# A change to a kernel

A Trainium2 kernel in raw Bass. Each change is traced through the code before it is run; then its result is given, and at the end why.

## The inputs

From the reference program:

~~~python
kernel_name = 'mk_conv_seq_d2_conv_nchw512_r2_78c13a'
~~~

The reference program's inputs, by name, type and shape:

~~~text
x: float32 [2, 256, 32, 32]
L0_conv_bn1_g: float32 [256]
L0_conv_bn1_b: float32 [256]
L0_conv_bn2_g: float32 [256]
L0_conv_bn2_b: float32 [256]
L0_conv_qw: float32 [8, 32, 32]
L0_conv_kw: float32 [8, 32, 32]
L0_conv_vw: float32 [8, 32, 32]
L0_conv_out_w: float32 [256, 256]
L0_conv_out_b: float32 [256]
L0_conv_off_dw_w: float32 [32, 1, 6, 6]
L0_conv_off_dw_b: float32 [32]
L0_conv_off_pw_w: float32 [2, 32]
L0_conv_cpb_w1: float32 [2, 64]
L0_conv_cpb_b1: float32 [64]
L0_conv_cpb_w2: float32 [64, 64]
L0_conv_cpb_b2: float32 [64]
L0_conv_cpb_w3: float32 [64, 1]
L0_conv_cpb_b3: float32 [1]
L0_conv_mlp_w1: float32 [1024, 256]
L0_conv_mlp_b1: float32 [1024]
L0_conv_mlp_w2: float32 [256, 1024]
L0_conv_mlp_b2: float32 [256]
L1_conv_W_qkv: float32 [256, 768]
L1_conv_b_qkv: float32 [768]
L1_conv_W_out: float32 [256, 256]
L1_conv_b_out: float32 [256]
~~~

## The kernel

This version passes the check below. Parts that the changes do not touch are left out, as marked.

~~~python
import concourse.bass as bass
from concourse import mybir
from contextlib import ExitStack
import numpy as np
P = 128
B, C, H, W = 2, 256, 32, 32
N = H * W
CT = C // P
T = B * CT
NH, D = 8, 32
G = B * NH
HP = P // D
KD = 8
J = KD * KD
FT = 4 * C // P
TAPS, STRIDE = 6, 4
PADW, PADR = W + 2, 36
CH = 64
HALF = N // 2
NK = N // P
# ... lines 21 to 32 stand in the diff
WS_POOL = 4
UNITS = 2 * NK
# ... lines 35 to 41 stand in the diff
NVEC = _at
def build(nc, d, out):
    fp32, bf16, fp16, fp32r = mybir.dt.float32, mybir.dt.bfloat16, mybir.dt.float16, mybir.dt.float32r
    i32 = mybir.dt.int32
    ALU, ACT, AX = mybir.AluOpType, mybir.ActivationFunctionType, mybir.AxisListType
    ctx = ExitStack()
    with ctx:
        def sb(name, shape, dt=fp32):
            return ctx.enter_context(nc.sbuf_tensor(name, shape, dt))
        def sem(name):
            return ctx.enter_context(nc.semaphore(name))
# ... lines 53 to 59 stand in the diff
        ident = sb("ident", [P, P])
        gridj = sb("gridj", [2 * G, J])
        gridq = sb("gridq", [2 * G, W])
        X = sb("X", [P, T, N])
        XN = sb("XN", [P, T, N])
        qpad = sb("qpad", [P, T * PADR + 4, PADW])
        qw = sb("qw", [P, CT, P])
        kw = sb("kw", [P, CT, P])
        vw = sb("vw", [P, CT, P])
        outw = sb("outw", [P, CT, C])
        m1 = sb("m1", [P, CT, 4 * C])
        m2 = sb("m2", [P, FT, C])
        late = qpad[:, :, :].rearrange("p a b -> p (a b)")
# ... lines 73 to 76 left out
        conv = sb("conv", [P, T * 9, KD])
        gel = sb("gel", [P, T * 9, KD])
        pwl = sb("pwl", [P, T, 2, G])
        off = sb("off", [2 * G, J])
# ... lines 81 to 105 stand in the diff
        smax, ssum, srec = ([sb(f"{n}{i}", [P, NK]) for i in range(2)] for n in ("smax", "ssum", "srec"))
        pos = BT[0:2 * G, 0:4, :].rearrange("p a b -> p (a b)")
        pp = BT[0:2 * G, 4:8, :].rearrange("p a b -> p (a b)")
        pn = BT[0:2 * G, 8:12, :].rearrange("p a b -> p (a b)")
        s3 = BT[0:2 * G, 12:16, :].rearrange("p a b -> p (a b)")
# ... lines 111 to 113 left out
        prob = [big[:, 10 + i // 2, HALF * (i % 2):HALF * (i % 2 + 1)] for i in range(4)]
        ao = big[:, 2:6, :]
        hm = big[:, 6:10, :].rearrange("p a b -> p (a b)").rearrange("p (f n) -> p f n", f=FT)
        spt = [qpad[:, :, :].rearrange("p a b -> p (a b)")[0:2 * G, N * a:N * (a + 1)].bitcast(bf16) for a in range(3)]
# ... lines 118 to 125 stand in the diff
            return vec[:, a:a + n]
        ld_vec, ld_bd, ld_w1, ld_late, ld_w2 = (sem(x) for x in ("ld_vec", "ld_bd", "ld_w1", "ld_late", "ld_w2"))
        ld_x = [sem(f"ld_x{b}") for b in range(B)]
        cleared = sem("cleared")
        dve_chain = sem("dve_chain")
        scales_ready, xn_ready, q_ready, q_saved = (sem(x) for x in ("scales_ready", "xn_ready", "q_ready", "q_saved"))
        xT_ready, xT_saved, conv_ready, gelu_ready = (sem(x) for x in ("xT_ready", "xT_saved", "conv_ready", "gelu_ready"))
        pwl_ready, pw_ready, off_ready, gxy_ready = (sem(x) for x in ("pwl_ready", "pw_ready", "off_ready", "gxy_ready"))
        grid_out, grid_in, w1p_ready, wl1_ready, wl1_saved = (sem(x) for x in ("grid_out", "grid_in", "w1p_ready", "wl1_ready", "wl1_saved"))
        pn_ready, ln_ready, sparts_ready, s_in = (sem(x) for x in ("pn_ready", "ln_ready", "sparts_ready", "s_in"))
        s_out = [sem(f"s_out{a}") for a in range(3)]
        ws_ready, kv_ready, kv_saved, k_ready, v_ready, k_saved, v_saved = (
# ... lines 138 to 145 stand in the diff
            sem(x) for x in ("shifted", "exped", "normed", "aT_ready", "aT_saved", "o_ready", "o_saved"))
        y_ready, x1_ready, xn2_ready, hid_ready, hid_saved, m_ready, x2_ready = (
            sem(x) for x in ("y_ready", "x1_ready", "xn2_ready", "hid_ready", "hid_saved", "m_ready", "x2_ready"))
        p_ready, f_hi, f_lo = (sem(x) for x in ("p_ready", "f_hi", "f_lo"))
        parts_out = [sem("parts_out0"), sem("parts_out1")]
        rec_done, qw_scaled, kv_cleared = sem("rec_done"), sem("qw_scaled"), sem("kv_cleared")
        vv_ready, vv_saved = sem("vv_ready"), sem("vv_saved")
        st_in = [sem("st_in0"), sem("st_in1")]
        sc_ready, mx_ready, pr_ready, pT_ready, pTh_ready, pTl_ready, oo_ready, oo_saved = (
            sem(x) for x in ("sc_ready", "mx_ready", "pr_ready", "pT_ready", "pTh_ready", "pTl_ready", "oo_ready", "oo_saved"))
        pF_ready, pFh_ready, pFl_ready = sem("pF_ready"), sem("pFh_ready"), sem("pFl_ready")
        v_done = sem("v_done")
        sums_column, o_sum, o_done = sem("sums_column"), sem("o_sum"), sem("o_done")
        rT_ready, rT_saved, fin_ready, fin_saved, stored = (
            sem(x) for x in ("rT_ready", "rT_saved", "fin_ready", "fin_saved", "stored"))
        V = big[:, 0:4, :].rearrange("p a b -> p (a b)").rearrange("p (n j d) -> p n j d", j=NK, n=G)
        V3 = BT[:, 0:13, :].rearrange("p a b -> p (a b)").bitcast(bf16)[:, 0:NK * G * VW].rearrange("p (n j w) -> p n j w", j=NK, n=G)
# ... lines 163 to 169 left out
        part = [[XN[:, 2 * i + a, :].bitcast(fp32r) for a in range(2)] for i in range(2)]
# ... lines 171 to 180 left out
        def _(sp):
            sp.dma_start(vec[:, :], d["vecs"]).then_inc(ld_vec, 16)
            for b in range(B):
                sp.dma_start(X[:, CT * b:CT * (b + 1), :], x_v[:, b]).then_inc(ld_x[b], 16)
            sp.dma_start(ident[:, :], d["ident"]).then_inc(ld_vec, 16)
            sp.dma_start(gridj[:, :], d["gridj"]).then_inc(ld_vec, 16)
            sp.dma_start(gridq[:, :], d["gridq"]).then_inc(ld_vec, 16)
            for h in range(2):
                sp.dma_start(w2[CH * h:CH * (h + 1), :], d["cw2"]).then_inc(ld_w2, 16)
            sp.dma_start(perm[:, :], d["perm"]).then_inc(ld_w2, 16)
            sp.wait_ge(cleared, 3)
            for w, src in ((qw, "qwT"), (kw, "kwT"), (vw, "vwT")):
                for h in range(HP):
                    sp.dma_start(w[D * h:D * (h + 1), :, D * h:D * (h + 1)],
                                 d[src].rearrange("(t h) c o -> h c t o", h=HP)[h]).then_inc(ld_bd, 16)
            sp.wait_ge(gxy_ready, 1)
            sp.dma_start(grid_d, gxy[:, :]).then_inc(grid_out, 16)
# ... lines 198 to 227 stand in the diff
            sp.wait_ge(wl1_saved, 1)
# ... lines 229 to 234 stand in the diff
                for a, ready in enumerate((f_hi, f_lo)):
                    sp.wait_ge(ready, n + 1)
                    sp.dma_start(dst[a, P * t:P * (t + 1), :], part[which][a].bitcast(fp32)).then_inc(parts_out[which], 16)
            def load_head(i, n):
# ... lines 239 to 258 left out
            for n in range(T):
                for hf in range(2):
                    sp.wait_ge(fin_saved, 2 * n + hf + 1)
                    sp.dma_start(out_v[:, n // CT, n % CT, HALF * hf:HALF * (hf + 1)],
                                 X[:, n, HALF * hf:HALF * (hf + 1)]).then_inc(stored, 16)
# ... lines 264 to 281 stand in the diff
                row = PADR * t + 1
                pool.tensor_copy(XN[:, t, :].rearrange("p (a b) -> p a b", b=W), qpad[:, row:row + H, 1:1 + W]).then_inc(q_copied, 1)
# ... lines 284 to 296 stand in the diff
                pool.tensor_tensor(pr, pr, srec[u % 2][:, :].unsqueeze(2).to_broadcast((P, NK, J)), ALU.mult).then_inc(normed, 1)
            pool.wait_ge(ld_late, 16 * 6)
            pool.tensor_scalar(wqkv[:, :, 0:C], wqkv[:, :, 0:C], SCALE, None, ALU.mult).then_inc(qw_scaled, 1)
            pool.tensor_scalar(v("bq", 0, CT), v("bq", 0, CT), SCALE, None, ALU.mult).then_inc(qw_scaled, 1)
            pool.wait_ge(aT_ready, G)
            pool.memset(V3[:, :, :, 3 * D:VW], 1.0 / PSCALE).then_inc(sums_column, 1)
            def low0T(u):
                pool.tensor_tensor(PTL[u % 2][:, 0:HALF], PF[u % 2], PTH[u % 2][:, 0:HALF], ALU.subtract).then_inc(pFl_ready, 1)
            def add_up(u, k):
                pool.wait_ge(oo_saved, UNITS * k + u + 3)
                pool.tensor_tensor(OS[u % 2], O3[u % 2][:, 0:D], O3[u % 2][:, D:2 * D], ALU.add).then_inc(o_sum, 1)
                pool.wait_ge(o_sum, UNITS * k + u + 1)
                pool.tensor_tensor(RES[:, u % NK, 2 * k + u // NK, :], OS[u % 2], O3[u % 2][:, 2 * D:3 * D], ALU.add).then_inc(o_done, 1)
# ... lines 310 to 314 left out
            with pool.Fori(0, G // 2) as k:
                for i in range(UNITS):
                    pool.wait_ge(pFh_ready, UNITS * k + i + 2)
                    low0T(i + 1)
                    if i >= 1:
                        add_up(i - 1, k)
# ... lines 321 to 327 stand in the diff
                act.wait_ge(ld_x[t // CT], 16)
                act.activation(XN[:, t, :], X[:, t, :], ACT.Identity, scale=sc[:, t % CT:t % CT + 1],
                               bias=v("bn1_b", t % CT)).then_inc(xn_ready, 1)
            for r in range(2 * T):
                act.wait_ge(xT_ready, r + 1)
                act.activation(xnT[:, r // 2, HALF * (r % 2):HALF * (r % 2 + 1)], bank(r), ACT.Identity).then_inc(xT_saved, 1)
            act.wait_ge(conv_ready, 1)
            act.activation(gel[:, :, :], conv[:, :, :], ACT.Gelu, bias=v("dw_b")).then_inc(gelu_ready, 1)
            act.wait_ge(pw_ready, 1)
            act.activation(off[:, :], ps[0:2 * G, 0:J], ACT.Tanh).then_inc(off_ready, 1)
            act.wait_ge(pn_ready, 1)
            act.activation(pp, pp, ACT.Ln, bias=1.0).then_inc(ln_ready, 1)
            act.wait_ge(pn_ready, 2)
            act.activation(pn, pn, ACT.Ln, bias=1.0).then_inc(ln_ready, 1)
            act.wait_ge(grid_in, 16)
            for i in range(NK + 1):
                dst, src, pixel = (hx[:, :], gb[:, 0, :], v("px")) if i == 0 else (wsm[:, i - 1, :], gb[:, 1, :], v("py", i - 1))
# ... lines 345 to 350 stand in the diff
            act.wait_ge(kv_cleared, 2)
            for h in range(HP):
                act.activation(ks[D * h:D * (h + 1), :, h, :], bank(2)[D * h:D * (h + 1), 0:T * J].rearrange("p (t j) -> p t j", t=T),
                               ACT.Identity, scale=SCALE).then_inc(k_saved, 1)
            act.wait_ge(v_ready, 1)
            for i in range(2):
                act.activation(vs[J * i:J * (i + 1), :, :, D * i:D * (i + 1)],
# ... lines 358 to 374 stand in the diff
                    act.activation(prob[u % 4], prob[u % 4], ACT.Exp).then_inc(exped, 1)
                if u >= 2:
                    e = u - 2
                    t, i = e // 4, e % 4
# ... lines 379 to 381 left out
                    act.activation(att[t % 2][:, :, :, P * i:P * (i + 1)], bank(2 + e % 2).rearrange("p (h c q) -> p h c q", h=2, c=2),
                                   ACT.Identity).then_inc(aT_saved, 1)
                    if i == 1 and t >= 1:
                        act.wait_ge(o_ready, t)
                        act.activation(ao[:, t - 1, :], bank(4 + 2 * ((t - 1) % 2), 2), ACT.Identity).then_inc(o_saved, 1)
            act.wait_ge(o_ready, T)
            act.activation(ao[:, T - 1, :], bank(4 + 2 * ((T - 1) % 2), 2), ACT.Identity).then_inc(o_saved, 1)
            for n in range(T):
                for ct in range(CT):
                    b, hf = n // 2, n % 2
                    act.wait_ge(x1_ready, CT * n + ct + 1)
                    act.activation(XN[:, CT * b + ct, HALF * hf:HALF * (hf + 1)], X[:, CT * b + ct, HALF * hf:HALF * (hf + 1)],
                                   ACT.Identity, scale=sc[:, CT + ct:CT + ct + 1], bias=v("bn2_b", ct)).then_inc(xn2_ready, 1)
            for n in range(T):
                for f in range(FT):
                    act.wait_ge(hid_ready, FT * n + f + 1)
                    act.activation(hm[:, f, :], bank(f % 4), ACT.Gelu, bias=v("mlp_b1", f)).then_inc(hid_saved, 1)
            act.wait_ge(qw_scaled, 2)
            for n in range(2 * T):
# ... lines 401 to 406 left out
                act.activation(part[i][0], bank(2 * i, 2), ACT.Identity, bias=v(("bq", "bk")[which], t % CT)).then_inc(f_hi, 1)
            def exps(u):
                act.activation(PR[u % 2], bank(2 * (u % 2), 2), ACT.Exp, bias=aneg[u % 2][:, :]).then_inc(pr_ready, 1)
            def full0(u):
                act.activation(PF[u % 2], bank(4), ACT.Copy, scale=PSCALE).then_inc(pF_ready, 1)
            def high1T(u):
                act.activation(PTH[u % 2][:, HALF:N], bank(5), ACT.Copy, scale=PSCALE).then_inc(pTh_ready, 1)
            def outputs(u, k):
# ... lines 415 to 417 left out
                act.activation(O3[u % 2], bank(6 + u % 2)[:, 0:3 * D], ACT.Copy, scale=arec[u % 2][:, :]).then_inc(oo_saved, 1)
# ... lines 419 to 438 left out
            for n in range(2 * T):
                act.wait_ge(rT_ready, n + 1)
                act.activation(rT[:, n // 2, HALF * (n % 2):HALF * (n % 2 + 1)], bank(n % 4), ACT.Identity).then_inc(rT_saved, 1)
        @block.vector
        def _(dve):
            chain = [0]
            def link(ins):
                chain[0] += 1
                ins.then_inc(dve_chain, 1)
                dve.wait_ge(dve_chain, chain[0])
# ... lines 449 to 455 stand in the diff
            link(dve.tensor_tensor(w1p[:, 2, :], w1r[:, :], w1p[:, 1, :], ALU.subtract))
            dve.tensor_copy(w1f[:, :, :], w1p[:, :, :]).then_inc(w1p_ready, 1)
            dve.wait_ge(cleared, 5)
            for h in range(HP):
                for t in range(T):
                    last = dve.tensor_copy(pwl[D * h:D * (h + 1), t, :, HP * t + h], vec[D * h:D * (h + 1), VEC["pw"][0]:VEC["pw"][0] + 2])
            last.then_inc(pwl_ready, 1)
            for r in range(2 * T):
                t, hf = r // 2, r % 2
                dve.wait_ge(q_ready, r + 1)
                row = PADR * t + 1 + (H // 2) * hf
                dve.tensor_copy(qpad[:, row:row + H // 2, 1:1 + W], bank(r).rearrange("p (a b) -> p a b", b=W)).then_inc(q_saved, 1)
            dve.wait_ge(q_saved, 2 * T)
            for tap in range(TAPS * TAPS):
                ky, kx = tap // TAPS, tap % TAPS
                src = qpad[:, ky:ky + STRIDE * (T * 9 - 1) + 1:STRIDE, kx:kx + STRIDE * (KD - 1) + 1:STRIDE]
                if tap == 0:
                    link(dve.tensor_scalar(conv[:, :, :], src, v("dw_w", 0), None, ALU.mult))
                else:
                    link(dve.scalar_tensor_tensor(conv[:, :, :], src, v("dw_w", tap), conv[:, :, :], ALU.mult, ALU.add))
            dve.sem_inc(conv_ready, 1)
            dve.wait_ge(off_ready, 1)
            link(dve.scalar_tensor_tensor(vpos[:, :], off[:, :], 4.0, gridj[:, :], ALU.mult, ALU.add))
            link(dve.tensor_scalar(npos[:, :], vpos[:, :], 2.0 / (KD - 1), -1.0, ALU.mult, ALU.add))
            link(dve.tensor_scalar(gxy[:, :], npos[:, :], 1.0, W / 2.0, ALU.add, ALU.mult))
            link(dve.tensor_scalar(gxy[:, :], gxy[:, :], -0.5, None, ALU.add))
            dve.sem_inc(gxy_ready, 1)
            shape = (2 * G, J, W)
            r3 = "p (j q) -> p j q"
            link(dve.tensor_tensor(pos.rearrange(r3, j=J), gridq[:, :].unsqueeze(1).to_broadcast(shape),
                                   npos[:, :].unsqueeze(2).to_broadcast(shape), ALU.subtract))
            dve.tensor_scalar(pp, pos, 0.0, None, ALU.max).then_inc(pn_ready, 1)
            dve.tensor_scalar(pn, pos, -1.0, 0.0, ALU.mult, ALU.max).then_inc(pn_ready, 1)
            link(dve.memset(w3s[:, :], 0.0))
            for h in range(2):
# ... lines 491 to 497 stand in the diff
            link(dve.tensor_tensor(pos, s3, spt[0], ALU.subtract))
            dve.tensor_copy(spt[1], pos).then_inc(sparts_ready, 1)
            dve.wait_ge(sparts_ready, 2)
            dve.tensor_tensor(spt[2], pos, spt[1], ALU.subtract).then_inc(sparts_ready, 1)
            dve.wait_ge(wl1_ready, 1)
            dve.tensor_copy(wl1[:, :, :], bank(0)[:, 0:4 * CH].rearrange("p (k c) -> p k c", k=4)).then_inc(wl1_saved, 1)
            dve.wait_ge(hat_ready, 1)
# ... lines 505 to 525 stand in the diff
                if u < G:
                    sim = bank(u % 2).rearrange("p (i j) -> p i j", j=J)
                    dve.wait_ge(qk_ready, u + 1)
                    dve.tensor_reduce(smax[u % 2][:, :], sim, AX.X, ALU.max).then_inc(max_found, 1)
                if u >= 1:
                    pr = prob[(u - 1) % 4].rearrange("p (i j) -> p i j", j=J)
                    dve.wait_ge(exped, u)
                    dve.tensor_reduce(ssum[(u - 1) % 2][:, :], pr, AX.X, ALU.add).then_inc(sum_found, 1)
                if u < G:
                    dve.wait_ge(max_found, u + 1)
                    dve.tensor_scalar(smax[u % 2][:, :], smax[u % 2][:, :], v("cb3"), None, ALU.add).then_inc(max_moved, 1)
# ... lines 537 to 541 left out
                if u < G:
# ... lines 543 to 545 left out
                    dve.scalar_tensor_tensor(prob[u % 4].rearrange("p (i j) -> p i j", j=J), sim, v("cb3"),
                                             smax[u % 2][:, :].unsqueeze(2).to_broadcast(shape), ALU.add, ALU.subtract).then_inc(shifted, 1)
            for n in range(T):
                b, hf = n // 2, n % 2
                for ct in range(CT):
# ... lines 551 to 553 left out
                    dve.scalar_tensor_tensor(xs, bank(r % 4), v("out_b", ct), xs, ALU.add, ALU.add).then_inc(x1_ready, 1)
            for n in range(T):
                b, hf = n // 2, n % 2
                for ct in range(CT):
# ... lines 558 to 561 left out
                    dve.scalar_tensor_tensor(xs, bank(4 + r % 4), v("mlp_b2", ct), xs, ALU.add, ALU.add).then_inc(x2_ready, 1)
            for n in range(2 * NK):
                b, jt = n // NK, n % NK
                dve.wait_ge(vv_ready, n + 1)
                dve.tensor_tensor(V[:, NH * b:NH * (b + 1), jt, :], bank(4 + n % 4)[:, 0:C].rearrange("p (n d) -> p n d", d=D),
                                  bv[:, :, :], ALU.add).then_inc(vv_saved, 1)
            def v_part(n, b):
# ... lines 569 to 575 left out
                elif n == 1:
                    ins = dve.scalar_tensor_tensor(vr, v0, 1.0 / PSCALE, v3[0], ALU.mult, ALU.subtract)
                elif n == 2:
                    ins = dve.tensor_copy(v3[1], vr)
                else:
                    ins = dve.tensor_tensor(v3[2], vr, v3[1], ALU.subtract)
# ... lines 582 to 584 left out
            for n in range(2 * T):
# ... lines 586 to 588 left out
                dve.scalar_tensor_tensor(part[i][1], bank(2 * i, 2), v(("bq", "bk")[which], t % CT), part[i][0].bitcast(fp32),
                                         ALU.add, ALU.subtract).then_inc(f_lo, 1)
# ... lines 591 to 593 left out
            def high0T(u):
                dve.tensor_copy(PTH[u % 2][:, 0:HALF], PF[u % 2]).then_inc(pFh_ready, 1)
            def low1T(u):
                dve.scalar_tensor_tensor(PTL[u % 2][:, HALF:N], bank(5), PSCALE, PTH[u % 2][:, HALF:N],
                                         ALU.mult, ALU.subtract).then_inc(pTl_ready, 1)
# ... lines 599 to 623 left out
            for n in range(2 * T):
                b, ct, hf = n // 4, n // 2 % 2, n % 2
                xs = X[:, CT * b + ct, HALF * hf:HALF * (hf + 1)]
                dve.wait_ge(fin_ready, n + 1)
# ... lines 628 to 636 stand in the diff
            pe.wait_ge(ld_vec, 64)
            for r in range(2 * T):
                pe.wait_ge(q_saved, r + 1)
                for i in range(4):
                    k = 4 * (r % 2) + i
                    last = pe.transpose(bank(r)[:, P * i:P * (i + 1)], XN[:, r // 2, P * k:P * (k + 1)], ident[:, :])
# ... lines 643 to 645 left out
            pe.wait_ge(xT_saved, 2 * T)
            for t in range(T):
                last = pe.matmul(ps[0:2 * G, 0:J], pwl[:, t, :, :].rearrange("p c g -> p (c g)"), gel[:, 9 * t:9 * t + KD, :],
# ... lines 649 to 654 stand in the diff
                    for a in range(3):
                        last = pe.matmul(bank(0)[CH * h:CH * (h + 1), CH * k:CH * (k + 1)], sel[:, a, k, :], w1f[:, a, :],
                                         start=(a == 0), stop=(a == 2))
            last.then_inc(wl1_ready, 1)
            for k in range(NK):
# ... lines 660 to 663 left out
                for t in range(T):
                    for h in range(HP):
                        g = HP * t + h
                        last = pe.matmul(ps[D * h:D * (h + 1), 512 + J * t:512 + J * (t + 1)],
                                         xnT[:, t, P * k + D * h:P * k + D * (h + 1)], wsm[:, k, J * g:J * (g + 1)],
                                         start=(k == 0 and t == 0), stop=(k == NK - 1), skip_group_check=True)
            last.then_inc(kv_ready, 1)
            pe.wait_ge(kv_saved, 1)
            for t in range(T):
                last = pe.matmul(bank(2)[:, J * t:J * (t + 1)], kw[:, t % CT, :], kvs[:, t, :], start=True, stop=True)
            last.then_inc(k_ready, 1)
            for t in range(T):
                for i in range(2):
# ... lines 677 to 733 stand in the diff
                    pe.wait_ge(shifted, u - 1)
                sim = bank(u % 2).rearrange("p (f h j) -> p f h j", f=2, h=HP)
                for h in range(HP):
                    pe.matmul(sim[:, :, h, :], BT[:, HP * t + h, P * i:P * (i + 1)], perm[:, :],
                              start=(h == 0), stop=False, skip_group_check=True)
                for hf in range(2):
                    last = pe.matmul(bank(u % 2)[:, 256 * hf:256 * (hf + 1)], XN[:, t, P * (4 * hf + i):P * (4 * hf + i + 1)],
                                     ks[:, t, :, :].rearrange("p h j -> p (h j)"), start=False, stop=True, skip_group_check=True)
                last.then_inc(qk_ready, 1)
            def values(t):
# ... lines 744 to 746 left out
                for hf in range(2):
                    for c in range(2):
                        a = 512 * (4 + 2 * (t % 2) + hf)
# ... lines 750 to 757 stand in the diff
            pe.wait_ge(v_saved, 2)
            sims(0)
            sims(1)
            for u in range(G):
# ... lines 762 to 768 left out
                for i in range(4):
                    last = pe.transpose(bank(2 + u % 2)[:, P * i:P * (i + 1)], prob[u % 4][:, P * i:P * (i + 1)], ident[:, :])
# ... lines 771 to 774 left out
            for n in range(T):
                b, hf = n // 2, n % 2
# ... lines 777 to 785 left out
            for n in range(T):
                b, hf = n // 2, n % 2
# ... lines 788 to 873 left out
            for n in range(2 * T):
                t, hf = n // 2, n % 2
# ... lines 876 to 883 left out
            for n in range(2 * T):
                b, ct, hf = n // 4, n // 2 % 2, n % 2
# ... lines 886 to 892 left out
def kernel(**inputs):
    import numpy as _np
# ... lines 895 to 897 left out
    a = {k: _np.asarray(v) for k, v in inputs.items()}
    L0, L1 = "L0_conv_", "L1_conv_"
    def col(x):
        return x.reshape(-1, P).T
    def rep(x, n):
        return _np.tile(x, (n, 1))
    bqkv = a[L1 + "b_qkv"].reshape(NH, 3, D)
    part = _np.arange(P)
    vecs = _np.concatenate([
# ... lines 907 to 931 stand in the diff
        "x": a["x"].reshape(B, C, N), "vecs": vecs, "ident": _np.eye(P, dtype=_np.float32),
# ... lines 933 to 939 stand in the diff
    }
    arrays = {k: _np.ascontiguousarray(v) for k, v in arrays.items()}
    nc = _bacc.Bacc("TRN2", target_bir_lowering=False, num_devices=1)
    d = {k: nc.dram_tensor("in_" + k, v.shape, _mybir.dt.from_np(v.dtype), kind="ExternalInput").ap() for k, v in arrays.items()}
    out = nc.dram_tensor("out", (B, C, N), _mybir.dt.float32, kind="ExternalOutput").ap()
    build(nc, d, out)
    r = _run(nc, [{"in_" + k: v for k, v in arrays.items()}], core_ids=[0])
    return _np.asarray(r.results[0]["out"]).reshape(B, C, H, W)
~~~

## The check

Each version is built for the chip and then run in the instruction-level simulator with its race detector on. The run must end, and the outputs must be finite and agree with the reference within bounds. A version can fail by a data race, a semaphore race, a deadlock, NaN or inf, wrong values, a read of memory that it has not written, or a refusal by the build. The simulator fills memory that was never written with NaN and refuses most reads of bytes that still belong to an earlier tile.

## Change 1, to the kernel above

~~~diff
--- before.py
+++ after.py
@@ -21,12 +21,13 @@
 BN_INV = 1.0 / float(np.sqrt(np.float32(1.0 + 1e-5)))
 SCALE = D ** -0.5
 CHUNKS, PAIRS = 8, 32
-AHEADQ, AHEAD1 = 2, 4
-HRING, H2RING, BURST = 4, 8, 4
+PIECE = 16
+AHEADQ, AHEAD1 = 2, 6
+HRING, H2RING, BURST, ZRING = 4, 8, 4, 3
 PARTS_S = [0, 0, 1, 1, 0, 2]
 PARTS_W = [0, 1, 0, 1, 2, 0]
 NR = len(PARTS_S)
-KROWS = 32 + 16 + 2 * NR
+KROWS = 32 + 16 + NR + 3
 Q_STACK, K_STACK = [0, 0, 1, 1], [0, 1, 0, 1]
 VW = 3 * D + 1
 PSCALE = 2.0 ** 12
@@ -35,7 +36,7 @@
 VEC = {}
 _at = 0
 for _n, _w in [("bn1_g", 2), ("bn1_b", 2), ("bn2_g", 2), ("bn2_b", 2), ("out_b", 2), ("mlp_b2", 2), ("b_out", 2),
-               ("mlp_b1", 8), ("dw_w", 36), ("dw_b", 1), ("cb1", 1), ("cb2", 1), ("cw1T", 2), ("cw3", 1), ("one_rows", 1), ("cb3", 1), ("pw", 2),
+               ("mlp_b1", 8), ("dw_w", 36), ("dw_b", 1), ("cw1x", 1), ("cw1y", 1), ("cb1", 1), ("zero", 1), ("cb2", 1), ("cw3", 1), ("one_rows", 1), ("cb3", 1), ("pw", 2),
                ("bq", 2), ("bk", 2), ("px", 1), ("py", 8)]:
     VEC[_n] = (_at, _w)
     _at += _w
@@ -53,7 +54,8 @@
         def dram(name, shape, dt):
             return nc.dram_tensor(name, shape, dt, kind="Internal").ap()
         grid_d = dram("grid_d", [2 * G, J], fp32)
-        s_d = dram("s_d", [3, 2, G, J * W], bf16)
+        s_f = dram("s_f", [2 * G, J * W], fp32)
+        s_d = dram("s_d", [3, G, J * W], bf16)
         q_d = dram("q_d", [2, G * D, N], fp32)
         k_d = dram("k_d", [2, G * D, N], fp32)
         vec = sb("vec", [P, NVEC])
@@ -81,25 +83,26 @@
         vpos = sb("vpos", [2 * G, J])
         npos = sb("npos", [2 * G, J])
         gxy = sb("gxy", [2 * G, J])
-        w1s = sb("w1s", [3, CH])
-        w1r = sb("w1r", [3, CH])
-        w1p = sb("w1p", [3, 3, CH], bf16)
+        w1s = sb("w1s", [2, CH])
+        w1r = sb("w1r", [2, CH])
+        w1p = sb("w1p", [2, 3, CH], bf16)
         wl1 = sb("wl1", [P, 4, CH], bf16)
         w2 = sb("w2", [P, CH])
         w3s = sb("w3s", [P, 64])
         perm = sb("perm", [P, P])
-        w1f = sb("w1f", [3, 3, CH])
-        sx = sb("sx", [P, G + 1, CHUNKS, W], bf16)
-        sy = sb("sy", [P, G + 1, CHUNKS, W], bf16)
+        w1f = sb("w1f", [2, 3, CH])
+        neg = sb("neg", [P, 2])
+        S = sb("S", [P, G, CHUNKS, W], bf16)
+        raw = sb("raw", [P, 2, J // 2 * W])
+        U = sb("U", [P, HALF])
         BT = sb("BT", [P, G, HALF])
         big = sb("big", [P, 12, N])
         kvs = sb("kvs", [P, T, J])
         ks = sb("ks", [P, T, HP, J])
         vs = sb("vs", [P, T, 2, 2 * D])
-        mv = [sb(f"mv{i}", [P, N], bf16) for i in range(2)]
         gb = m1[:, :, :]
         hx = m2[:, 0:4, :].rearrange("p a b -> p (a b)")
-        sel = m2[0:3, 4:7, :].rearrange("p a b -> p (a b)").rearrange("p (a k n) -> p a k n", a=3, k=4)
+        sel = m2[0:2, 4:7, :].rearrange("p a b -> p (a b)").rearrange("p (a k n) -> p a k n", a=3, k=4)
         h1h, h1l = sb("h1h", [P, 4, HALF], fp32r), sb("h1l", [P, 4, HALF], fp32r)
         h1 = [big[:, 4 + i, :] for i in range(HRING)]
         h2 = [big[:, i + i // 4 * 4, :] for i in range(H2RING)]
@@ -118,8 +121,8 @@
         ps = ctx.enter_context(nc.psum_tensor("ps", [P, 8 * 512], fp32))
         def bank(i, n=1):
             return ps[:, 512 * i:512 * (i + n)]
-        z1 = [bank(i) for i in range(3)]
-        z2 = [bank(3, 2), bank(5, 2)]
+        z2 = [bank(2 * i, 2) for i in range(ZRING)]
+        V1 = bank(6)
         zb = bank(7)
         def v(name, i=0, n=1):
             a = VEC[name][0] + i
@@ -138,8 +141,10 @@
             sem(x) for x in ("ws_ready", "kv_ready", "kv_saved", "k_ready", "v_ready", "k_saved", "v_saved"))
         abs_ready, hat_ready, ws_pool = sem("abs_ready"), sem("hat_ready"), sem("ws_pool")
         q_copied, qk_ready = sem("q_copied"), sem("qk_ready")
-        mv_ready, z1_ready, h1_ready, z2_ready, h2_ready, l3_done = (
-            sem(x) for x in ("mv_ready", "z1_ready", "h1_ready", "z2_ready", "h2_ready", "l3_done"))
+        raw_in, uv_ready, h1_ready, z2_ready, h2_ready, l3_done = (
+            sem(x) for x in ("raw_in", "uv_ready", "h1_ready", "z2_ready", "h2_ready", "l3_done"))
+        sf_ready, sf_out, fold_ready, fold_saved, neg_ready = (
+            sem(x) for x in ("sf_ready", "sf_out", "fold_ready", "fold_saved", "neg_ready"))
         bias_saved, w3_ready = sem("bias_saved"), sem("w3_ready")
         max_found, max_moved, sum_found, sum_inverted = (sem(x) for x in ("max_found", "max_moved", "sum_found", "sum_inverted"))
         shifted, exped, normed, aT_ready, aT_saved, o_ready, o_saved = (
@@ -198,30 +203,31 @@
             sp.wait_ge(grid_out, 16)
             sp.dma_start(gb[:, :, :].rearrange("p a b -> p (a b)"),
                          grid_d.rearrange("a b -> (a b)").partition_broadcast(P)).then_inc(grid_in, 16)
-            sv = s_d.rearrange("a c g (m n) -> a c m g n", m=8)
+            sv = s_d.rearrange("a g (m n) -> a m g n", m=8)
+            sf = s_f.rearrange("(c g) n -> g c n", c=2)
+            def load_raw(g):
+                for x in range(2):
+                    sp.dma_start(raw[CH * x:CH * (x + 1), :, :], sf[g][:, N * x:N * (x + 1)].partition_broadcast(CH)).then_inc(raw_in, 16)
             def send(a):
                 sp.wait_ge(sparts_ready, a + 1)
-                sp.dma_start(s_d[a].rearrange("c g n -> (c g) n"), spt[a]).then_inc(s_out[a], 16)
-            def place(c, r):
-                dst = (sx, sy)[c]
-                row = NR * c + r
-                sp.dma_start(dst[row:row + 113:16, 0:G, :, :].rearrange("p g a b -> p g (a b)"), sv[PARTS_S[r], c]).then_inc(s_in, 16)
+                sp.dma_start(s_d[a], spt[a][G:2 * G, :]).then_inc(s_out[a], 16)
+            def place(r):
+                sp.dma_start(S[r:r + 113:16, :, :, :].rearrange("p g a b -> p g (a b)"), sv[PARTS_S[r]]).then_inc(s_in, 16)
+            sp.wait_ge(sf_ready, 1)
+            sp.dma_start(s_f, s3).then_inc(sf_out, 16)
             send(0)
+            sp.wait_ge(sf_out, 16)
+            load_raw(0)
             sp.wait_ge(s_out[0], 16)
-            sp.wait_ge(cleared, 6 + G + 1)
-            rows = [[(c, r) for r in range(NR) if PARTS_S[r] == a for c in range(2)] for a in range(3)]
-            for c, r in rows[0][:3]:
-                place(c, r)
-            send(1)
-            for c, r in rows[0][3:]:
-                place(c, r)
-            sp.wait_ge(s_out[1], 16)
-            send(2)
-            for c, r in rows[1]:
-                place(c, r)
-            sp.wait_ge(s_out[2], 16)
-            for c, r in rows[2]:
-                place(c, r)
+            sp.wait_ge(cleared, 7)
+            rows = [[r for r in range(NR) if PARTS_S[r] == a] for a in range(3)]
+            for a in range(3):
+                if a > 0:
+                    sp.wait_ge(s_out[a], 16)
+                for r in rows[a]:
+                    place(r)
+                if a < 2:
+                    send(a + 1)
             sp.wait_ge(ws_pool, WS_POOL)
             sp.wait_ge(ws_ready, NK - WS_POOL)
             sp.wait_ge(q_copied, T)
@@ -229,6 +235,9 @@
             for dst, src, n in ((outw, "out_wT", CT), (m1, "m1T", CT), (m2, "m2T", FT), (wqkv, "wqkv", CT), (wout, "wout", CT)):
                 sp.dma_start(dst[:, :, :], d[src].rearrange("(t p) n -> p t n", p=P)).then_inc(ld_late, 16)
             sp.dma_start(bv[:, :, :], d["bv"].partition_broadcast(P)).then_inc(ld_late, 16)
+            for g in range(1, G):
+                sp.wait_ge(uv_ready, 4 * g)
+                load_raw(g)
             def send_parts(n):
                 which, t = n % 2, n // 2
                 dst = (q_d, k_d)[which]
@@ -264,18 +273,14 @@
             sp.wait_ge(stored, 16 * 2 * T)
         @block.gpsimd
         def _(pool):
-            for m in (qw[:, :, :], kw[:, :, :], vw[:, :, :], qpad[:, :, :], pwl[:, :, :, :], sy[:, :, :, :]):
+            for m in (qw[:, :, :], kw[:, :, :], vw[:, :, :], qpad[:, :, :], pwl[:, :, :, :]):
                 pool.memset(m, 0.0).then_inc(cleared, 1)
             for m in (ks[:, :, :, :], vs[:, :, :, :]):
                 pool.memset(m, 0.0).then_inc(kv_cleared, 1)
             pool.wait_ge(ld_vec, 64)
-            for g in range(G + 1):
-                pool.tensor_copy(sx[:, g, :, :], v("one_rows").unsqueeze(2).to_broadcast((P, CHUNKS, W))).then_inc(cleared, 1)
-            def spread(i, g, jj):
-                shape = (P, H, W)
-                pool.tensor_tensor(mv[i][:, :].rearrange("p (a b) -> p a b", a=H),
-                                   sx[:, g, jj, :].unsqueeze(1).to_broadcast(shape),
-                                   sy[:, g, jj, :].unsqueeze(2).to_broadcast(shape), ALU.add).then_inc(mv_ready, 1)
+            for i in range(2):
+                pool.tensor_copy(S[:, 8 * i:8 * (i + 1), :, :].rearrange("p g a b -> p (g a) b"),
+                                 v("one_rows").unsqueeze(2).to_broadcast((P, 8 * CHUNKS, W))).then_inc(cleared, 1)
             pool.wait_ge(q_saved, 2 * T)
             pool.wait_ge(xT_ready, 2 * T)
             for t in range(T):
@@ -284,13 +289,6 @@
             for k in range(WS_POOL):
                 pool.wait_ge(hat_ready, k + 2)
                 pool.tensor_tensor(wsm[:, k, :], wsm[:, k, :], hx[:, :], ALU.mult).then_inc(ws_pool, 1)
-            pool.wait_ge(s_in, 16 * 2 * NR)
-            spread(0, 0, 0)
-            spread(1, 0, 1)
-            for g in range(G):
-                for c in range(2, CHUNKS + 2):
-                    pool.wait_ge(z1_ready, PAIRS * g + 4 * (c - 1))
-                    spread(c % 2, g + c // CHUNKS, c % CHUNKS)
             for u in range(G):
                 pr = prob[u % 4].rearrange("p (i j) -> p i j", j=J)
                 pool.wait_ge(sum_inverted, u + 1)
@@ -321,7 +319,6 @@
                 add_up(UNITS - 1, k)
         @block.scalar
         def _(act):
-            act.dma_start(w1s[:, :], d["cw1"]).then_inc(ld_w1, 16)
             act.dma_start(sel, d["sel"]).then_inc(ld_w1, 16)
             act.wait_ge(scales_ready, 1)
             for t in range(T):
@@ -345,6 +342,17 @@
                 act.activation(dst, src, ACT.Abs, scale=-1.0, bias=pixel).then_inc(abs_ready, 1)
                 act.wait_ge(abs_ready, i + 1)
                 act.activation(dst, dst, ACT.Relu, scale=-1.0, bias=1.0).then_inc(hat_ready, 1)
+            def operands(p):
+                g, hc = p // 2, p % 2
+                piece = raw[:, :, :].rearrange("p d (k c q) -> p d k (c q)", k=4, c=CHUNKS)[:, :, :, HALF // 4 * hc:HALF // 4 * (hc + 1)]
+                act.wait_ge(raw_in, 32 * (g + 1))
+                if p > 0:
+                    act.wait_ge(h1_ready, PIECE * p)
+                act.activation(U[:, :].rearrange("p (k n) -> p k n", k=4), piece[:, 0], ACT.Identity, scale=v("cw1x")).then_inc(uv_ready, 1)
+                act.activation(V1.rearrange("p (k n) -> p k n", k=4), piece[:, 1], ACT.Identity, scale=neg[:, 0:1],
+                               bias=neg[:, 1:2]).then_inc(uv_ready, 1)
+            act.wait_ge(neg_ready, 1)
+            operands(0)
             act.wait_ge(kv_ready, 1)
             act.activation(kvs[:, :, :], bank(1)[:, 0:T * J].rearrange("p (t j) -> p t j", t=T), ACT.Identity).then_inc(kv_saved, 1)
             act.wait_ge(k_ready, 1)
@@ -358,17 +366,14 @@
                                bank(3)[J * i:J * (i + 1), :].rearrange("p (t c o) -> p t c o", t=T, c=2)[:, :, :, D * i:D * (i + 1)],
                                ACT.Identity).then_inc(v_saved, 1)
             def relu2(m):
-                act.activation(h2[m % H2RING], z2[m % 2], ACT.Relu, bias=v("cb2")).then_inc(h2_ready, 1)
-            for m in range(AHEADQ):
+                act.activation(h2[m % H2RING], z2[m % ZRING], ACT.Relu).then_inc(h2_ready, 1)
+            for m in range(PAIRS * G):
                 act.wait_ge(z2_ready, m + 1)
+                if m >= H2RING:
+                    act.wait_ge(l3_done, m // BURST - 1)
                 relu2(m)
-            for g in range(G):
-                for i in range(PAIRS):
-                    m = PAIRS * g + i + AHEADQ
-                    act.wait_ge(z2_ready, m + 1)
-                    if m >= H2RING:
-                        act.wait_ge(l3_done, m // BURST - 1)
-                    relu2(m)
+                if m % PIECE == PIECE - HRING and m // PIECE + 1 < 2 * G:
+                    operands(m // PIECE + 1)
             for u in range(G + 2):
                 if u < G:
                     act.wait_ge(shifted, u + 1)
@@ -449,7 +454,10 @@
             dve.wait_ge(ld_vec, 64)
             dve.tensor_scalar(sc[:, 0:CT], v("bn1_g", 0, CT), BN_INV, None, ALU.mult).then_inc(scales_ready, 1)
             dve.tensor_scalar(sc[:, CT:2 * CT], v("bn2_g", 0, CT), BN_INV, None, ALU.mult)
-            dve.wait_ge(ld_w1, 32)
+            dve.tensor_scalar(neg[:, :], v("cw1y", 0, 2), -1.0, None, ALU.mult).then_inc(neg_ready, 1)
+            dve.wait_ge(fold_ready, 1)
+            dve.tensor_copy(w1s[:, :], bank(7)[0:2, 0:CH]).then_inc(fold_saved, 1)
+            dve.wait_ge(fold_saved, 1)
             link(dve.tensor_copy(w1p[:, 0, :], w1s[:, :]))
             link(dve.tensor_tensor(w1r[:, :], w1s[:, :], w1p[:, 0, :], ALU.subtract))
             link(dve.tensor_copy(w1p[:, 1, :], w1r[:, :]))
@@ -491,7 +499,8 @@
                 last = dve.tensor_copy(w3s[CH * h:CH * (h + 1), 31 + h:32 + h], vec[CH * h:CH * (h + 1), VEC["cw3"][0]:VEC["cw3"][0] + 1])
             last.then_inc(w3_ready, 1)
             dve.wait_ge(ln_ready, 2)
-            link(dve.tensor_tensor(s3, pp, pn, ALU.subtract))
+            dve.tensor_tensor(s3, pp, pn, ALU.subtract).then_inc(sf_ready, 1)
+            dve.wait_ge(sf_ready, 1)
             dve.wait_ge(q_copied, T)
             dve.tensor_copy(spt[0], s3).then_inc(sparts_ready, 1)
             dve.wait_ge(sparts_ready, 1)
@@ -505,21 +514,25 @@
             for k in range(WS_POOL, NK):
                 dve.wait_ge(hat_ready, k + 2)
                 dve.tensor_tensor(wsm[:, k, :], wsm[:, k, :], hx[:, :], ALU.mult).then_inc(ws_ready, 1)
-            def relu1(m):
-                for a in range(2):
-                    n = 2 * (m % PAIRS) + a
-                    dve.tensor_scalar(h1[m % HRING][:, HALF * a:HALF * (a + 1)], z1[n % 3], 0.0, None, ALU.max).then_inc(h1_ready, 1)
+            def hidden1(m):
+                c, w, hf = m % PAIRS // 4, m % 4 // 2, m % 2
+                shape = (P, 2, HALF // W, W)
+                r5 = "p (w y c q) -> p w y c q"
+                u, vv = (x.rearrange(r5, w=2, y=2, c=4)[:, w, :, c % 4, :] for x in (U[:, :], V1))
+                dve.tensor_tensor(h1[m % HRING].rearrange("p (y a b) -> p y a b", y=2, b=W), u.unsqueeze(2).to_broadcast(shape),
+                                  vv[:, :, HALF // W * hf:HALF // W * (hf + 1)].unsqueeze(3).to_broadcast(shape), ALU.max).then_inc(h1_ready, 1)
             dve.sem_inc(bias_saved, 1)
-            for m in range(AHEAD1):
-                dve.wait_ge(z1_ready, m + 1)
-                relu1(m)
-            for g in range(G):
-                for m in range(AHEAD1, PAIRS + AHEAD1):
-                    dve.wait_ge(z1_ready, PAIRS * g + m + 1)
-                    dve.wait_ge(z2_ready, PAIRS * g + m - HRING + 1)
-                    relu1(m)
-                dve.wait_ge(l3_done, PAIRS // BURST * (g + 1))
-                dve.tensor_copy(BT[:, g, :], zb).then_inc(bias_saved, 1)
+            for m in range(PAIRS * G + AHEAD1):
+                if m < PAIRS * G:
+                    if m % PIECE == 0:
+                        dve.wait_ge(uv_ready, 2 * (m // PIECE + 1))
+                    if m >= HRING:
+                        dve.wait_ge(z2_ready, m - HRING + 1)
+                    hidden1(m)
+                g = (m - AHEAD1 + 1) // PAIRS - 1
+                if g >= 0 and (m - AHEAD1 + 1) % PAIRS == 0:
+                    dve.wait_ge(l3_done, PAIRS // BURST * (g + 1))
+                    dve.tensor_copy(BT[:, g, :], zb).then_inc(bias_saved, 1)
             dve.wait_ge(bias_saved, G + 1)
             shape = (P, NK, J)
             for u in range(G + 1):
@@ -628,9 +641,15 @@
                 dve.scalar_tensor_tensor(xs, bank(4 + n % 4), v("b_out", ct), xs, ALU.add, ALU.add).then_inc(fin_saved, 1)
         @block.tensor
         def _(pe):
+            pe.wait_ge(ld_vec, 64)
+            pe.wait_ge(ld_w2, 16 * 3)
+            pe.matmul(bank(7)[0:2, 0:CH], v("cw1y", 0, 2)[0:CH, :], w2[0:CH, :], start=True, stop=False)
+            pe.matmul(bank(7)[0:2, 0:CH], v("zero", 0, 2)[0:CH, :], ident[0:CH, 0:CH], start=False, stop=True).then_inc(fold_ready, 1)
             pe.wait_ge(ld_bd, 16 * 3 * HP)
             for t in range(T):
                 pe.wait_ge(xn_ready, t + 1)
+                if t == T - 1:
+                    pe.wait_ge(fold_saved, 1)
                 for hf in range(2):
                     pe.matmul(bank(2 * t + hf), qw[:, t % CT, :], XN[:, t, HALF * hf:HALF * (hf + 1)],
                               start=True, stop=True).then_inc(q_ready, 1)
@@ -649,6 +668,7 @@
                                  start=(t == 0), stop=(t == T - 1))
             last.then_inc(pw_ready, 1)
             pe.wait_ge(w1p_ready, 1)
+            pe.wait_ge(ld_w1, 16)
             pe.wait_ge(off_ready, 1)
             for k in range(4):
                 for h in range(2):
@@ -677,57 +697,49 @@
                     last = pe.matmul(bank(3)[J * i:J * (i + 1), P * t:P * (t + 1)], kvs[:, t, :], vw[:, t % CT, :],
                                      start=True, stop=True)
             last.then_inc(v_ready, 1)
-            def layer1(m, g):
-                i = m % PAIRS
-                c, w, hf = m // 4, m % 4 // 2, m % 2
-                if m % 4 == 0:
-                    pe.wait_ge(mv_ready, CHUNKS * g + c + 1)
-                for r in range(2):
-                    for a in range(2):
-                        last = pe.matmul(z1[(2 * i + r) % 3][CH * a:CH * (a + 1), :], wl1[CH * r:CH * r + KROWS, 2 * w + a, :],
-                                         mv[c % 2][CH * r:CH * r + KROWS, HALF * hf:HALF * (hf + 1)], start=True, stop=True)
-                last.then_inc(z1_ready, 1)
+            def offset(m):
+                g, c, w, hf = m // PAIRS, m % PAIRS // 4, m % 4 // 2, m % 2
+                rows = HALF // W
+                for y in range(2):
+                    for x in range(2):
+                        pe.matmul(z2[m % ZRING][CH * y:CH * (y + 1), HALF * x:HALF * (x + 1)],
+                                  wl1[CH * x:CH * x + KROWS, 2 * w + y, :],
+                                  S[CH * x:CH * x + KROWS, g, c, rows * hf:rows * (hf + 1)].unsqueeze(2).to_broadcast((KROWS, rows, W)),
+                                  start=True, stop=False, skip_group_check=True)
             def layer2(m):
-                for r in range(2):
-                    for a in range(2):
-                        last = pe.matmul(z2[m % 2][CH * a:CH * (a + 1), HALF * r:HALF * (r + 1)], w2[CH * r:CH * (r + 1), :],
-                                         h1[m % HRING][CH * r:CH * (r + 1), HALF * a:HALF * (a + 1)], start=True, stop=True)
+                for y in range(2):
+                    for x in range(2):
+                        last = pe.matmul(z2[m % ZRING][CH * y:CH * (y + 1), HALF * x:HALF * (x + 1)], w2[CH * x:CH * (x + 1), :],
+                                         h1[m % HRING][CH * x:CH * (x + 1), HALF * y:HALF * (y + 1)],
+                                         start=False, stop=True, skip_group_check=True)
                 last.then_inc(z2_ready, 1)
             def layer3(m):
-                a = 31 - 2 * (m // 2)
+                a = 31 - 2 * (m % PAIRS // 2)
                 for k in range(4):
                     last = pe.matmul(zb[32 * k:32 * (k + 1), :], w3s[:, a:a + 32],
                                      h2[(m + k // 2) % H2RING][:, HALF * (k % 2):HALF * (k % 2 + 1)],
-                                     start=(m == 0), stop=(m == PAIRS - 2))
+                                     start=(m % PAIRS == 0), stop=(m % PAIRS == PAIRS - 2))
                 return last
-            pe.wait_ge(ld_w2, 16 * 3)
             pe.wait_ge(w3_ready, 1)
             pe.wait_ge(wl1_saved, 1)
+            pe.wait_ge(s_in, 16 * NR)
             pe.wait_ge(k_saved, HP)
             pe.wait_ge(v_saved, 2)
-            def by_dve(m):
-                return 2 * (m + 1)
-            for m in range(2):
-                if m == 1:
-                    pe.wait_ge(h1_ready, 1)
-                layer1(m, 0)
-            for m in range(AHEADQ):
-                pe.wait_ge(h1_ready, by_dve(m) + 1)
-                layer1(m + 2, 0)
-                layer2(m)
-            for g in range(G):
-                for i in range(PAIRS):
-                    m = PAIRS * g + i + AHEADQ
-                    pe.wait_ge(h1_ready, by_dve(m + 1) if i + AHEAD1 == PAIRS else by_dve(m) + 1)
-                    layer1(i + AHEAD1, g)
-                    pe.wait_ge(h2_ready, m - 1)
+            for m in range(PAIRS * G + AHEADQ):
+                if m < PAIRS * G:
+                    if m >= ZRING:
+                        pe.wait_ge(h2_ready, m - ZRING + 1)
+                    offset(m)
+                    pe.wait_ge(h1_ready, m + 1)
                     layer2(m)
-                    if i % BURST == BURST - 1:
-                        if i == BURST - 1:
-                            pe.wait_ge(bias_saved, g + 1)
-                        for n in range(i - BURST + 1, i, 2):
-                            last = layer3(n)
-                        last.then_inc(l3_done, 1)
+                n = m - AHEADQ + 1
+                if n > 0 and n % BURST == 0:
+                    if n % PAIRS == BURST:
+                        pe.wait_ge(bias_saved, n // PAIRS + 1)
+                    pe.wait_ge(h2_ready, n)
+                    for i in range(n - BURST, n, 2):
+                        last = layer3(i)
+                    last.then_inc(l3_done, 1)
             def sims(u):
                 t, i = u // 4, u % 4
                 if u >= 2:
@@ -750,8 +762,7 @@
                         last = pe.matmul(ps[2 * D * c:2 * D * (c + 1), a:a + HALF], vs[:, t, c, :], att[t % 2][:, hf, c, :],
                                          start=True, stop=True)
                 last.then_inc(o_ready, 1)
-            pe.wait_ge(h1_ready, 2 * (PAIRS * G + AHEAD1))
-            pe.wait_ge(h2_ready, PAIRS * G + AHEADQ)
+            pe.wait_ge(h2_ready, PAIRS * G)
             pe.wait_ge(bias_saved, G + 1)
             pe.wait_ge(q_copied, T)
             pe.wait_ge(k_saved, HP)
@@ -907,25 +918,23 @@
         col(a[L0 + "bn1_g"]), col(a[L0 + "bn1_b"]), col(a[L0 + "bn2_g"]), col(a[L0 + "bn2_b"]), col(a[L0 + "out_b"]),
         col(a[L0 + "mlp_b2"]), col(a[L1 + "b_out"]), col(a[L0 + "mlp_b1"]),
         rep(a[L0 + "off_dw_w"].reshape(D, TAPS * TAPS), HP), rep(a[L0 + "off_dw_b"].reshape(D, 1), HP),
-        rep(a[L0 + "cpb_b1"].reshape(CH, 1), 2), rep(a[L0 + "cpb_b2"].reshape(CH, 1), 2),
-        rep(a[L0 + "cpb_w1"].T, 2), rep(a[L0 + "cpb_w3"], 2), (part % 32 // 3 == 4).astype(_np.float32).reshape(P, 1),
+        rep(a[L0 + "cpb_w1"].T, 2), rep(a[L0 + "cpb_b1"].reshape(CH, 1), 2), _np.zeros((P, 1), _np.float32),
+        rep(a[L0 + "cpb_b2"].reshape(CH, 1), 2), rep(a[L0 + "cpb_w3"], 2), (part % 16 // 3 == 2).astype(_np.float32).reshape(P, 1),
         rep(a[L0 + "cpb_b3"].reshape(1, 1), P),
         rep(a[L0 + "off_pw_w"].T, HP), col(bqkv[:, 0].reshape(-1)), col(bqkv[:, 1].reshape(-1)),
         (part % W).reshape(P, 1).astype(_np.float32),
         (4 * _np.arange(NK)[None, :] + (part // W)[:, None]).astype(_np.float32)], axis=1)
-    sel = _np.zeros((3, 3, 4, CH), _np.float32)
-    for q in range(2):
-        for jh in range(2):
-            k = 2 * q + jh
+    sel = _np.zeros((2, 3, 4, CH), _np.float32)
+    for w in range(2):
+        for y in range(2):
             for r in range(NR):
-                for c in range(2):
-                    sel[c, PARTS_W[r], k, 32 * q + 16 * jh + NR * c + r] = 1.0
+                sel[0, PARTS_W[r], 2 * w + y, 32 * w + 16 * y + r] = 1.0
             for r in range(3):
-                sel[2, r, k, 32 * q + 2 * NR + r] = 1.0
+                sel[1, r, 2 * w + y, 32 * w + 16 * y + NR + r] = 1.0
     perm = _np.zeros((P, P), _np.float32)
     for row in range(P):
-        k, c, w, half = row // 32, row % 32 // 4, row % 4 // 2, row % 2
-        perm[row, J * (k // 2) + 16 * (2 * half + w) + 8 * (k % 2) + c] = 1.0
+        k, c, w, y = row // 32, row % 32 // 4, row % 4 // 2, row % 2
+        perm[row, J * (k // 2) + 8 * (4 * (k % 2) + 2 * w + y) + c] = 1.0
     j = _np.arange(J)
     gq = (2.0 * _np.arange(W, dtype=_np.float32) / _np.float32(W - 1) - 1.0).astype(_np.float32)
     arrays = {
@@ -933,7 +942,7 @@
         "gridj": _np.concatenate([_np.tile(j % KD, (G, 1)), _np.tile(j // KD, (G, 1))]).astype(_np.float32),
         "gridq": _np.tile(gq, (2 * G, 1)),
         "qwT": a[L0 + "qw"].transpose(0, 2, 1), "kwT": a[L0 + "kw"].transpose(0, 2, 1), "vwT": a[L0 + "vw"].transpose(0, 2, 1),
-        "cw1": _np.concatenate([a[L0 + "cpb_w1"], a[L0 + "cpb_b1"].reshape(1, CH)]), "cw2": a[L0 + "cpb_w2"],
+        "cw2": a[L0 + "cpb_w2"],
         "sel": sel, "perm": perm,
         "out_wT": a[L0 + "out_w"].T, "m1T": a[L0 + "mlp_w1"].T, "m2T": a[L0 + "mlp_w2"].T,
         "wqkv": a[L1 + "W_qkv"].reshape(C, NH, 3, D).transpose(0, 2, 1, 3).reshape(C, 3 * C), "wout": a[L1 + "W_out"], "bv": bqkv[:, 2],
~~~

### Trace

**Step 1. Hunks in order.**
- Constants: `AHEAD1` becomes 6, `PIECE = 16` and `ZRING = 3` are added, and `KROWS` becomes 32+16+6+3 = 57.
- `VEC` and `vecs`: `cw1x, cw1y, cb1, zero, cb2` in place of `cb1, cb2, cw1T`.
- DRAM: `s_f` is added and `s_d` loses its c axis.
- SBUF: `sx`, `sy`, `mv` go; `S`, `raw`, `U`, `neg` arrive; `w1s`, `w1r`, `w1p`, `w1f`, `sel` shrink to 2 partitions.
- PSUM: `z2` takes banks 0-1, 2-3, 4-5; `V1` is bank 6; `zb` stays bank 7.
- Semaphores: `raw_in, uv_ready, sf_ready, sf_out, fold_*, neg_ready` in, `mv_ready, z1_ready` out.
- SP: sends `s3`, places 6 row sets, loads `raw` per g. Pool: fills `S`, loses `spread`.
- ACT: `operands(p)`. DVE: fold copy, `hidden1`. PE: fold, `offset`, `layer2`, `layer3`.
- Host: `sel`, `perm`, `one_rows`, removal of `cw1`.

**Step 2. Does the algebra hold?** `v("cw1y", 0, 2)` covers cw1y and cb1, and `v("zero", 0, 2)` covers zero and cb2. Bank 7 row 0 is therefore cw1y·W2, and row 1 is cb1·W2 + cb2. `hidden1` forms max(ux, -(vy+b)); `offset` adds W2ᵀ(vy+b)+b2 back. The sum is W2ᵀ relu(ux+vy+b)+b2, so the missing bias in `relu2` is right.

**Step 3. Indices.** `S` partition 16m+r with m = 4x+2w+y holds j = 8m+c. `sel` puts its rows at 32w+16y+r, and the ones at +6..8 match `part % 16 // 3 == 2`. The last used row is 48+8 = 56, so 57 rows suffice. `layer3` puts pair m at row 32k+4c+2w+y with k = 2hf+x, and `perm` decodes exactly that. `vecs` column order matches `VEC`.

**Step 4. Fold on bank 7.** PE waits `ld_vec` 64 and `ld_w2` 48, neither of which depends on a compute engine. DVE copies after `fold_ready`. At t = 3 the q projection takes banks 6 and 7 and first executes `pe.wait_ge(fold_saved, 1)`. That line closes it. Both fold matmuls have K=64 and M=2, which is legal.

**Step 5. SP traffic.** `sf_ready` precedes the `s3` DMA, and `sf_out` precedes `load_raw(0)`. `cleared` totals 5+2 = 7, as awaited before `place`. Six places give `s_in` 96 = 16·NR. Each `spt` send is awaited before the late loads reuse `qpad`. Reload g of `raw` waits `uv_ready` 4g, meaning that all four activations of g-1 have read it; `raw_in` reaches 32(g+1) only with that load.

**Step 6. Main loop liveness.** At m=12 ACT runs `operands(1)`, which needs `h1_ready` 16. `hidden1(15)` needs `z2_ready` 12, already met because `relu2(12)` waited for 13. DVE at m=37 does `hidden1(37)`, then awaits `l3_done` 8. PE raises it at its m=33 (n=32), needing `h2_ready` 32. PE at m=37 (n=36) awaits `bias_saved` 2, which that DVE copy supplies. The last trips are PE m=513, n=512, `l3_done` 128, and DVE m=517, g=15. No cycle appears.

**Step 7. PSUM groups.** For one m, x chooses the bank and y the quadrants, so each `start=True` clears only its own region. `layer2` with `start=False` accumulates there. Row tiles x=0 and x=1 write different banks, as the Trainium skill's PSUM page demands. `z2[m % 3]` is rewritten after `h2_ready` m-2, which is `relu2(m-3)` done. `V1` in bank 6 is rewritten after `h1_ready` 16p. DVE takes one PSUM input (`V1`) and one SBUF input (`U`), which is legal.

**Step 8. What did the removed waits protect?** The old `relu1(m)` ran after `dve.wait_ge(z1_ready, m + 1)`. PE raised `z1_ready` in `layer1`, after the kv matmuls in its program and behind `pe.wait_ge(k_saved, HP)`. Every first write of `h1` was thus ordered after all reads of `wsm` and `xnT`.

In the new code `hidden1(0)` waits only `uv_ready` 2, and m < `HRING` skips the `z2_ready` wait for m = 0..3. `uv_ready` 2 comes from `operands(0)`, which stands before `act.wait_ge(kv_ready, 1)` and needs only `neg_ready` and `raw_in` 32. Neither waits for the kv matmuls. DVE's earlier wait on PE is `wl1_ready`, also raised before them.

**Step 9. Do those bytes matter?** `h1[i]` is `big[:, 4 + i, :]`, so slots 4 to 7 are written. The declarations of `wsm` and `xnT` are in left-out lines, so their place has to be settled from size. `wsm` is indexed k = 0..7 by G·J = 1024 fp32, or 32768 bytes per partition.

Printed tensors in bytes: vec 328, ident and grids 896, X and XN 32768, qpad 20128, qw/kw/vw 3072, outw/m1/m2 18432, conv/gel 2304, pwl 512, off to gxy 1024, w1s to w1f 1664, wl1/w2/w3s/perm 1536, neg 8, S/raw/U 18432, BT 32768, big 49152, kvs/ks/vs 7168, h1h/h1l 16384, softmax columns 192. The sum is 206768. The Trainium skill's SBUF page gives about 208 KiB, or 212992, so the space itself fits, but a separate `wsm` does not.

It must therefore alias a tensor of at least 32768 bytes, which leaves `BT` or `big`. In `BT` it would fill all 16 slots, `s3` in slots 12 to 15 included. DVE writes `s3` after `ln_ready` 2 while ACT, after its Ln work, writes `wsm` behind `grid_in`, and nothing orders the two. The version before would then race, yet it passes. So `wsm` lies in `big`. Eight consecutive N-slots out of twelve start at 0 to 4, and every such choice contains slots 4 to 7.

**Step 10. First trips against PE.** DVE finishes `wsm[:, 7]`, raises `ws_ready`, does `sem_inc(bias_saved)`, and at once may run `hidden1(0..3)` into slots 4 to 7. PE has yet to read `wsm[:, 7]` and possibly earlier chunks in the T·HP matmuls per k. Pool may still be multiplying `wsm[:, 0:4]` too. DVE waits on neither `ws_pool` nor `kv_ready`. `pe.wait_ge(h1_ready, m + 1)` orders PE after DVE, not DVE after PE. Engines are independent without a semaphore, so the overlap is unordered.

**Step 11. h2 for comparison.** `relu2` writes slots 0-3 and 8-11 after `z2_ready`, which PE raises past its kv reads. The fault is confined to `h1`.

**Step 12. Weighing.** Algebra, indices, banks and liveness close. What remains is the write of `h1[0..3]` over `wsm`, with the ordering once given by `z1_ready` gone. The alias rests on the byte sum rather than a printed declaration. The forecast is that the race detector reports DVE's first `hidden1` writes against PE's kv reads of `big`; corrupted kv values would only be a consequence.

Verdict before the run: it fails with a data race (chance of passing: 9 in 100).

### Result

The version failed with a data race.

~~~text
RaceCondition: Single-core race (core 0)
WRITE(big) without proper synchronization with prior op READ(big) which is PE instruction #71, but this WRITE is only synchronized with PE instructions through #70.
Prior Instruction I-4722 :  PE Matmult wait:S[ws_pool]>=1 out=[dt.float32@ps_set+512:[[4096, 32], [1, 64]]] in=[dt.float32@big_set+4096:[[12288, 128], [1, 64]], dt.float32@big_set:[[12288, 128], [1, 32]]] start_tensor_calc=True stop_tensor_calc=False tile_size=(128, 32) tile_position=(0, 0) 
Current Instruction I-3018 : DVE TensorTensor wait:S[uv_ready]>=2 out=[dt.float32@big_set+4096:[[12288, 128], [1, 1024]]] in=[dt.float32@U_set:[[512, 128], [128, 2], [0, 16], [1, 32]], dt.float32@ps_set+3072:[[4096, 128], [128, 2], [1, 16], [0, 32]]] op=AluOpType.max  update:S[h1_ready]++1
~~~

## Trying a fix

Steps 8 to 10 found this: DVE I-3018, `hidden1(0)`, waits only `uv_ready` 2 and writes `big_set+4096`, slot 4, still read by PE #71 I-4722, a kv matmul. DVE needs `kv_ready` 1 before its first four slots; one wait ahead of the loop covers all.

~~~diff
--- before.py
+++ after.py
@@ -523,4 +523,5 @@
                                   vv[:, :, HALF // W * hf:HALF // W * (hf + 1)].unsqueeze(3).to_broadcast(shape), ALU.max).then_inc(h1_ready, 1)
             dve.sem_inc(bias_saved, 1)
+            dve.wait_ge(kv_ready, 1)
             for m in range(PAIRS * G + AHEAD1):
                 if m < PAIRS * G:
~~~

The last kv matmul raises `kv_ready`, so all PE reads of `wsm` end before `hidden1(0)`, and Pool's and DVE's products, on which PE waits, come earlier still. DVE has raised `wl1_saved` and every `ws_ready` by then, so no cycle appears. The count of 1 is already used by ACT. The remaining risk is a second fault behind this one, in the new `raw`, `S` or PSUM traffic or in the values; the printed waits appear to order those. Chance of passing: 83 in 100.

The patched version passed the check.

The run confirms that `dve.wait_ge(kv_ready, 1)` closes the race without deadlock; the patched version was not run on a chip. It cures the fault and gives up the overlap of the first `hidden1` calls with the kv matmuls, later chunks included. Placing `operands(0)` after `act.wait_ge(kv_ready, 1)` should also mend it, untested. That PE waits for DVE's products, as the forecast says, rests on left-out lines.

## Why change 1 failed

A write must be ordered after another engine's earlier read of the same bytes, by one wait or by a chain of waits. The message applies this rule, and it agrees with the Trainium skill's page "Trainium Architecture — The Big Picture", by which engines run independently unless semaphores order them. Before the change `dve.wait_ge(z1_ready, m + 1)` protected these bytes. By that page a chip could compute kv from overwritten `wsm`; this was not run.

The trace in hindsight. Step 8 decided it by asking what the removed `z1_ready` wait had ordered. Step 9 could not see the declaration of `wsm`; it inferred the alias from a byte sum, which recounts to 206768 from the tensors it lists, and from an argument against `BT`. The message settles the place: `wsm` starts at slot 4 of `big`, inside the range of 0 to 4 given. At 1024 elements a chunk, `wsm[:, 7]`, which step 10 names, then lies in slot 11, outside slots 4 to 7; the chunks at stake are 0 to 3. Step 10 also named Pool's multiply of `wsm[:, 0:4]` as unordered with DVE. The message does not name that pair; in the patched version `kv_ready` orders it, provided that PE awaits all four `ws_pool` counts, of which the message shows the first.

To carry over. When a change removes a semaphore wait with the stage it served, list every buffer that wait also protected. Check the first trips of the new loop, where the ring's own wait is skipped, against earlier readers of aliased bytes.
